# A change to a kernel

A Trainium2 kernel in raw Bass. Each change is traced through the code before it is run; then its result is given, and at the end why.

## The inputs

The reference program's inputs, by name, type and shape:

~~~text
x: float32 [8, 128, 512]
ctx_4096: float32 [8, 128, 512]
pos_BxS2: int32 [8, 128]
mask_BxSxS2_bk0: bool [8, 128, 128]
mask_Bx1x4096_ff1: float32 [8, 1, 512]
mask_BxSxS2_ik0: int32 [8, 128, 128]
L0_xattn_position_bias: float32 [32, 128, 128]
L0_xattn_ln_weight: float32 [512]
L0_xattn_w_q: float32 [4096, 512]
L0_xattn_w_k: float32 [4096, 512]
L0_xattn_w_v: float32 [4096, 512]
L0_xattn_w_out: float32 [512, 4096]
L0_ffn_W_base: float32 [512, 512]
L0_ffn_b_base: float32 [512]
L0_ffn_W_router: float32 [8, 512]
L0_ffn_b_router: float32 [8]
L0_ffn_lora_A: float32 [8, 512, 16]
L0_ffn_lora_B: float32 [8, 16, 512]
L1_xattn_Wq: float32 [64, 128]
L1_xattn_bq: float32 [64]
L1_xattn_Wk: float32 [64, 128]
L1_xattn_bk: float32 [64]
L1_xattn_Wv: float32 [64, 128]
L1_xattn_bv: float32 [64]
L1_xattn_Wo: float32 [128, 64]
L1_xattn_bo: float32 [128]
L1_ffn_weight: int8 [512, 512]
L1_ffn_weight_scales: float16 [512]
L1_ffn_bias: float16 [1, 512]
L2_xattn_Wq: float32 [512, 4096]
L2_xattn_Wk: float32 [512, 1024]
L2_xattn_Wv: float32 [512, 1024]
L2_xattn_Wo: float32 [4096, 512]
L2_ffn_w1: float32 [1376, 512]
L2_ffn_w2: float32 [1376, 512]
L2_ffn_w3: float32 [512, 1376]
L3_xattn_Wq: float32 [512, 4096]
L3_xattn_Wk: float32 [512, 1024]
L3_xattn_Wv: float32 [512, 1024]
L3_xattn_Wo: float32 [4096, 512]
L3_xattn_q_norm_w: float32 [128]
L3_xattn_k_norm_w: float32 [128]
L3_ffn_A_w: float32 [512, 512]
L3_ffn_B_w: float32 [512, 512]
L3_ffn_Wq_w: float32 [16, 512]
L3_ffn_keys: float32 [64, 16]
~~~

## The kernel

This version passes the check below. Parts that the changes do not touch are left out, as marked.

~~~python
import math
from contextlib import ExitStack
import numpy as np
import concourse.bass as bass
from concourse import mybir
F32 = mybir.dt.float32
F32R = mybir.dt.float32r
BF16 = mybir.dt.bfloat16
F16 = mybir.dt.float16
I32 = mybir.dt.int32
I8 = mybir.dt.int8
U8 = mybir.dt.uint8
# ... lines 13 to 15 left out
P = 128
NB = 8
D = 512
DC = D // P
NT = NB * P
BANK = 512
H = 32
HI, LO = 0, 1
# ... lines 24 to 32 left out
class Steps:
    def __init__(self, engine, sem, base=0):
        self.engine, self.sem, self.base, self.n = engine, sem, base, 0
# ... lines 36 to 38 left out
    def wait(self):
        self.engine.wait_ge(self.sem, self.base + self.n)
class Stage:
    def __init__(self, nc, name):
        self.nc, self.name, self.ctx, self.sems = nc, name, ExitStack(), []
# ... lines 44 to 47 left out
    def sb(self, name, shape, dt=F32):
        return self.ctx.enter_context(self.nc.sbuf_tensor(f"{self.name}_{name}", shape, dt))
# ... lines 50 to 55 left out
def mm3(nc, out, lhs, rhs, first=True, last=True):
    for i, (a, b) in enumerate(PASSES):
        ins = nc.tensor.matmul(out, lhs(a), rhs(b), start=first and i == 0, stop=last and i == 2)
    return ins
def load_stage(nc, x, ident, ctx_t, x_in, ident_in, ctxt_in):
    st = Stage(nc, "load")
# ... lines 62 to 64 left out
    with nc.Block() as block:
# ... lines 66 to 77 left out
        def _(dve):
            for c in range(DC):
                dve.wait_ge(hi_done, c + 1)
                nc.vector.tensor_tensor(ctx_t[:, LO, c, :], raw[:, c, :],
                                        ctx_t[:, HI, c, :].bitcast(F32), ALU.subtract).then_inc(lo_done, 1)
            dve.wait_ge(lo_done, DC)
    st.close()
class Norm:
    def __init__(self, st, space):
        space = space[:, 0:11 * NB].rearrange("p (i b) -> p i b", b=NB)
        self.stats = space[:, 0:6, :].rearrange("p i b -> p (i b)").rearrange("p (b i) -> p b i", i=6)
        self.mv = space[:, 6:8, :].rearrange("p i b -> p (i b)").rearrange("p (b i) -> p b i", i=2)
        self.var, self.rstd, self.half = space[:, 8, :], space[:, 9, :], space[:, 10, :]
        self.var_ready, self.rstd_ready = st.sem("var_ready"), st.sem("rstd_ready")
        self.half_set = st.sem("half_set")
# ... lines 93 to 109 left out
class TransposedNorm:
    def __init__(self, nc, st, x, ident, h_t, banks, space, h, lnw_in=None, h2=None, sq=None):
        self.nc, self.x, self.ident, self.h_t, self.lnw_in, self.h, self.h2, self.sq = nc, x, ident, h_t, lnw_in, h, h2, sq
        self.tp = [bank.rearrange("p (c n) -> p c n", c=DC) for bank in banks]
        self.norm = Norm(st, space)
        self.rms = lnw_in is not None
        self.src = h2 if self.rms else h
        self.h_ready, self.tp_ready, self.hi_done, self.lo_done, self.own = (
            st.sem(n) for n in ("h_ready", "tp_ready", "hi_done", "lo_done", "norm_own"))
        if self.rms:
            self.ssq, self.ms, self.r2, self.lnw = (space[:, (i + 11) * NB:(i + 11) * NB + n]
                                                    for i, n in enumerate((NB, NB, NB, DC)))
            self.lnw_loaded, self.ssq_ready, self.ms_ready, self.r2_ready, self.ln_ready = (
                st.sem(n) for n in ("lnw_loaded", "ssq_ready", "rms_ready", "r2_ready", "ln_ready"))
# ... lines 124 to 134 left out
    def on_vector(self, dve):
# ... lines 136 to 154 left out
        for b in range(NB):
# ... lines 156 to 158 left out
            hi = self.h_t[:, HI, :, b * P:(b + 1) * P].bitcast(F32)
# ... lines 160 to 176 left out
    def on_scalar(self, act):
# ... lines 178 to 186 left out
        for b in range(NB):
# ... lines 188 to 190 left out
            if self.rms:
                for c in range(DC):
                    ins = nc.scalar.activation(dst[:, c, :], tile[:, c, :], ACT.Copy, scale=self.lnw[:, c:c + 1])
# ... lines 194 to 196 left out
class Place:
    def __init__(self, g, per, n):
        self.before = g * per + n if n or not isinstance(g, int) else g * per
        self.through = g * per + (n + 1)
        self.slot = n % 2
        self.turn = g * (per // 2) + (n // 2 + 1)
# ... lines 203 to 211 stand in the diff
        self.vcols = self.kvh * P
        self.v_per = BANK // self.vcols
        self.v_tiles = NB * kvb // self.v_per
        self.s_tiles = NB * self.keys // BANK
        self.b_per_s = NB // self.s_tiles
    def q_keys(self, head):
        return [("q", head, 0), ("q", head, 1)]
    def k_keys(self):
        if self.qknorm:
            return [("kt", t) for t in range(4)]
        return [("k", h, half) for h in range(self.kvh) for half in range(2)]
    def v_keys(self):
        return [] if self.qknorm else [("v", t) for t in range(self.v_tiles)]
    def joint_keys(self, ss=()):
        kv, kt = [("kv", n) for n in range(8)], [("kt", t) for t in range(4)]
        return list(ss) + kv[0:4] + kt[0:1] + kv[4:6] + kt[1:2] + kv[6:8] + kt[2:3] + kt[3:4]
    def in_segment(self, j, last):
        return not (last and j + 2 >= self.hpg), not (last and j == self.hpg - 1), not last and j == self.hpg - 1
    def first_a(self):
        order = []
        for head in (0, 1):
            order += self.q_keys(head) + ([("ss", head)] if self.qknorm else [])
        return order + (self.joint_keys() if self.qknorm else self.k_keys() + self.v_keys())
    def segment_a(self, j, last=False):
        q_next, _, kv_next = self.in_segment(j, last)
        q = self.q_keys(j + 2) if q_next else []
        out = [("o", j, b) for b in range(NB)] if (j + 1) % self.out_every == 0 else []
# ... lines 239 to 272 left out
class Share:
    def __init__(self, first, sizes, left, at):
        self.first, self.sizes, self.left, self.at = first, sizes, left, at
        assert sum(map(sum, at.values())) == NF4_STEPS * len(sizes) and left <= sizes[0]
# ... lines 277 to 285 left out
class Rounding:
    SCALE = 2.0 ** 60
    zero = NF4_CODE.index(0.0)
    def __init__(self, nc, st, flat_in, rounded, share, groups):
        code = np.array(NF4_CODE, np.float32)
        bounds = ((code[:-1] + code[1:]) * np.float32(0.5)).astype(np.float32)
        above = np.nextafter(bounds, np.float32(np.inf))
        self.terms = [(float(above[i]), float(code[i])) if i < self.zero else (float(bounds[i]), float(code[i + 1]))
                      for i in range(15)]
        self.nc, self.flat_in, self.rounded, self.groups, self.share = nc, flat_in, rounded, groups, share
        self.sizes, self.per_group = share.sizes, sum(share.sizes)
        cols = self.sizes[0] * NF4_BLOCK
        self.w = st.sb("nf_w", [P, cols])
        self.t = st.sb("nf_t", [P, 2, cols], BF16)
        self.acc = st.sb("nf_acc", [P, cols])
        self.top = st.sb("nf_top", [P, self.sizes[0]])
        self.inv = st.sb("nf_inv", [P, self.sizes[0]])
        self.shifts = st.sb("nf_shifts", [P, 15])
        (self.loaded, self.stored, self.shifts_set, self.own, self.v_ready, self.t_ready, self.t_used, self.done) = (
            st.sem(n) for n in ("nf_loaded", "nf_stored", "nf_shifts_set", "nf_own", "nf_v_ready", "nf_t_ready",
                                "nf_t_used", "nf_done"))
    def piece(self, g, n, last):
        before = sum(self.sizes[:n])
# ... lines 309 to 313 left out
    def set_up_on_vector(self, dve):
        dve.sem_inc(self.t_used, 2)
        dve.sem_inc(self.done, 1)
    def load(self, act, column, blocks):
        cols = blocks * NF4_BLOCK
        act.dma_start(self.w[:, 0:cols], self.flat_in[:, bass.ds(column, cols)]).then_inc(self.loaded, 16)
# ... lines 320 to 323 left out
    def store(self, act, number, column, blocks):
        cols = blocks * NF4_BLOCK
        act.wait_ge(self.done, number + 2)
        act.dma_start(self.rounded[:, bass.ds(column, cols)], self.acc[:, 0:cols]).then_inc(self.stored, 16)
    def on_scalar(self, act, g, last, first, end):
        for step in range(first, end):
            n, i = step // NF4_STEPS, step % NF4_STEPS
            number, column, blocks = self.piece(g, n, last)
            m = g * (15 * len(self.sizes)) + (15 * n + i - 1)
            cols = blocks * NF4_BLOCK
# ... lines 334 to 348 left out
            act.wait_ge(self.t_used, m + 1)
            self.nc.scalar.activation(self.t[:, (15 * n + i - 1) % 2, 0:cols], self.w[:, 0:cols], ACT.Identity,
                                      bias=self.shifts[:, i - 1:i], scale=self.SCALE).then_inc(self.t_ready, 1)
    def on_vector(self, dve, g, last, first, end):
        nc = self.nc
        for step in range(first, end):
            n, i = step // NF4_STEPS, step % NF4_STEPS
            number, _, blocks = self.piece(g, n, last)
            m = g * (15 * len(self.sizes)) + (15 * n + i - 1)
            cols = blocks * NF4_BLOCK
# ... lines 359 to 375 left out
            if i == NF4_STEPS - 1:
                dve.wait_ge(self.t_used, m + 2)
# ... lines 378 to 389 left out
            else:
                dve.wait_ge(self.t_used, m + 2)
                ins = nc.vector.scalar_tensor_tensor(acc, t, c, acc, inner, outer)
            ins.then_inc(self.t_used, 1)
    def finish(self, act):
        act.wait_ge(self.stored, (len(self.sizes) * (self.groups - 1) + 2) * 16)
class SideSteps:
    def __init__(self, emit, engine, g, last):
        self.emit, self.engine, self.g, self.last, self.at = emit, engine, g, last, 0
# ... lines 399 to 403 left out
def attention_stage(nc, plan, x, ident, ctx_t, h_t, pieces_in, mask_in=None, bias_in=None, rope_sb=None, kq_norm_in=None,
                    nf4=None, lnw_in=None):
    st = Stage(nc, plan.name)
    hpg, keys, kvh, kvb = plan.hpg, plan.keys, plan.kvh, plan.kvb
    rope, qknorm = plan.rope, plan.qknorm
# ... lines 409 to 413 left out
    if qknorm:
        wkv = st.sb("wkv", [P, 2, DC, 2, P], F32R)
    else:
        wk = st.sb("wk", [P, kvh, 2, DC, P], F32R)
        wv = st.sb("wv", [P, 2, DC, kvh, P], F32R)
    early = Stage(nc, plan.name + "_norm")
    norm_space = [early.sb("space", [P, 15 * NB]), early.sb("h", [P, NB, D])]
# ... lines 421 to 431 stand in the diff
    total = st.sb("total", [P, 2, NB])
    inv = st.sb("inv", [P, 2, NB])
    if masked:
        neg = st.sb("neg", [P, NB, P], BF16)
        words = prob[:, 1, :, 0:mask_in.shape[2]].bitcast(I32)
        mask = words if mask_in.shape[2] == P else words.bitcast(U8)
        mask_loaded, s_used = st.sem("mask_loaded"), st.sem("s_used")
# ... lines 439 to 444 left out
    if rope:
        cos, sin = rope_sb
        rot = st.sb("rot", [P, 4, 2, BANK])
        rot_ready, rot_sum, rot_hi, rot_lo = (st.sem(n) for n in ("rot_ready", "rot_sum", "rot_hi", "rot_lo"))
    if qknorm:
        q2 = st.sb("q2", [P, NT])
# ... lines 451 to 457 left out
        half_ = st.sb("half", [P, NB])
        ones = st.sb("ones", [P, 1])
        kqw = st.sb("kqw", [P, 2])
        kw = st.sb("kw", [P, 1])
        kqw_loaded, sq_done, ms_ready, rs_ready, kn_ready = (
            st.sem(n) for n in ("kqw_loaded", "sq_done", "ms_ready", "rs_ready", "kn_ready"))
    pa = st.ps("pa", [P, 2, BANK])
    pscore = st.ps("pscore", [P, 2, BANK])
    ptr = st.ps("ptr", [P, 2, BANK])
    pout = st.ps("pout", [P, 2, BANK])
    raw_loaded = [st.sem("raw_loaded0"), st.sem("raw_loaded1")]
    (split_done, a_ready, a_hi, a_used, s_ready, shift_ready, exp_done, inv_ready, norm_done,
     t_ready, t_hi, t_used, o_ready, o_hi, o_used, own, pool_set, pool_own) = (st.sem(n) for n in (
# ... lines 471 to 480 left out
        steps = SideSteps(rounding.on_scalar if emit_name == "scalar" else rounding.on_vector, engine, g, last)
# ... lines 482 to 488 left out
    class Orders:
        def __init__(self, g=None, last=False):
            first = g is None
            self.a_keys = plan.first_a() if first else plan.a_order(last)
            w_keys = plan.first_w() if first else plan.w_order(last)
            at = 0 if first else g
            def places(keys, first_n, group_n):
                return {k: Place(at, group_n, i + (0 if first else first_n)) for i, k in enumerate(keys)}
            fa, ga = plan.first_a(), plan.a_order()
            self.a = places(self.a_keys, len(fa), len(ga))
            self.hi = places(plan.hi_of(self.a_keys), len(plan.hi_of(fa)), len(plan.hi_of(ga)))
            self.ms = places(plan.ms_of(self.a_keys), len(plan.ms_of(fa)), len(plan.ms_of(ga)))
            self.rot = places(plan.rot_of(self.a_keys), len(plan.rot_of(fa)), len(plan.rot_of(ga)))
            self.w = places(w_keys, n_first_w, n_group_w)
# ... lines 503 to 506 left out
    with nc.Block() as block:
        @block.sync
        def _(sp):
# ... lines 510 to 528 left out
            def group(g, last):
                w = Orders(g, last).w
                for j in range(hpg):
                    for key in plan.segment_w(j, last):
                        load_piece(w[key])
                    if biased and plan.in_segment(j, last)[0]:
                        sp.wait_ge(bias_ready, g * hpg + (j + 1))
# ... lines 536 to 538 left out
        def _(pool):
            def split_piece(key, place, steps):
                src = raw[:, place.slot, :]
# ... lines 542 to 545 left out
                if kind != "o":
                    src = src.rearrange("p (c n) -> p c n", c=DC)
                pool.wait_ge(raw_loaded[place.slot], place.turn * 16)
                pool.sem_inc(piece_seen, 1)
                steps.mark(nc.gpsimd.tensor_scalar(dst(HI), src, 1.0, 0.0, ALU.mult, ALU.add))
                steps.wait()
                nc.gpsimd.tensor_tensor(dst(LO), src, dst(HI).bitcast(F32), ALU.subtract).then_inc(split_done, 1)
# ... lines 553 to 569 left out
            def sum_rotated(key, place):
                tile = key[2] + (2 if key[0] == "k" else 0)
                pool.wait_ge(rot_ready, place.through)
                nc.gpsimd.tensor_tensor(rot[:, tile, 0, :], rot[:, tile, 0, :], rot[:, tile, 1, :],
                                        ALU.add).then_inc(rot_sum, 1)
            def inverse_root(key, place):
                pool.wait_ge(ms_ready, place.through)
                if key[0] == "ss":
                    src, dst = qms[:, key[1] % 2, :], qsc[:, key[1] % 2, :]
                    nc.gpsimd.tensor_tensor(dst, src, half_[:, :], ALU.pow).then_inc(rs_ready, 1)
                else:
                    src, dst = kms[:, key[1], :], krs[:, key[1], :]
                    nc.gpsimd.tensor_tensor(dst, src, half_[:, 0:4], ALU.pow).then_inc(rs_ready, 1)
            norm.on_gpsimd(pool)
            if qknorm:
# ... lines 585 to 587 left out
                nc.gpsimd.tensor_tensor(kw[:, :], kqw[:, 0:1], kqw[:, 1:2], ALU.mult).then_inc(pool_set, 1)
# ... lines 589 to 598 left out
            for key, place in o.w.items():
                if key == ("q", 2):
                    pool.wait_ge(a_ready, o.a["q", 0, 1].through)
# ... lines 602 to 612 left out
            def group(g, last):
                o = Orders(g, last)
                steps = Steps(pool, pool_own, g * n_group_w + n_first_w)
                for j in range(hpg):
# ... lines 617 to 624 left out
                    for n, key in enumerate(pieces + [None]):
# ... lines 626 to 632 left out
                        if key[0] == "o" and plan.out_every == 2 and j % 2 == 0:
                            if j > 0:
                                pool.wait_ge(a_ready, o.a["o", j - 1, NB - 1].through)
                            elif not (isinstance(g, int) and g == 0):
                                pool.wait_ge(a_ready, g * n_group_a + (n_first_a - len(plan.v_keys())))
                        if key[0] == "q" and j > 0:
                            pool.wait_ge(a_ready, o.a["q", j + 1, 1].through)
# ... lines 640 to 652 left out
        def _(pe):
            def tile_of_a(place):
                if place.filled:
                    pe.wait_ge(a_used, place.last_but_one)
# ... lines 657 to 677 left out
            def keys_and_values(o, key):
                out = tile_of_a(o.a[key])
                for i, src in enumerate((ctx_t, h_t)):
                    for c in range(DC):
                        ins = mm3(nc, out[:, i * 2 * P:(i + 1) * 2 * P], lambda p: src[:, p, c, key[1] * P:(key[1] + 1) * P],
# ... lines 683 to 690 left out
            def values(o):
                for key in plan.v_keys():
                    out = tile_of_a(o.a[key])
                    for i in range(plan.v_per):
                        n = key[1] * plan.v_per + i
                        b, src = n // kvb, (ctx_t, h_t)[n % kvb]
                        for c in range(DC):
                            ins = mm3(nc, out[:, i * plan.vcols:(i + 1) * plan.vcols],
                                      lambda p: src[:, p, c, b * P:(b + 1) * P],
                                      lambda p: wv[:, p, c, :, :], c == 0, c == DC - 1)
                    ins.then_inc(a_ready, 1)
            def score_tiles(slot, kv_head, head, tiles):
                for t in tiles:
                    if not (isinstance(head, int) and head * NS + t < 2):
# ... lines 705 to 713 stand in the diff
                flat = prob[:, j % 2, :, :].rearrange("p b k -> p (b k)")
                pe.wait_ge(t_used, head * NS + (t + 1))
                for i in range(4):
                    ins = nc.tensor.transpose(ptr[:, t % 2, i * P:(i + 1) * P],
                                              flat[:, t * BANK + i * P:t * BANK + (i + 1) * P], ident[:, :])
                ins.then_inc(t_ready, 1)
            def weighed(j, head, n):
                col = (j if plan.own_kv else 0) * P
                pe.wait_ge(o_used, head * 2 + (n + 1))
                for t in range(n * NS // 2, (n + 1) * NS // 2):
                    pe.wait_ge(t_used, head * NS + (t + 3))
                    for i in range(bps):
# ... lines 726 to 734 stand in the diff
                for b in batches:
                    out = tile_of_a(o.a["o", j, b])
                    for i in heads:
                        ins = mm3(nc, out, lambda p: ot[:, i % plan.out_every, p, b * P:(b + 1) * P],
                                  lambda p: wo[:, i % 2, p, :], i == heads[0], i == heads[-1])
                    ins.then_inc(a_ready, 1)
            def parts_ready(o, key):
                if rope:
                    pe.wait_ge(rot_lo, o.rot[key].through)
                else:
                    pe.wait_ge(a_used, o.a[key].through)
            norm.on_tensor(pe)
            o = Orders()
            if qknorm:
                pe.wait_ge(pool_set, n_set)
            for head in (0, 1):
                pe.wait_ge(split_done, o.w["q", head].through)
                query_half(o, head, 0)
                query_half(o, head, 1)
                if qknorm:
                    query_squares(o, head, 2 * (head + 1))
            pe.wait_ge(split_done, o.w["k", 0, kvh - 1].through)
            if qknorm:
                pe.wait_ge(split_done, o.w["v", 0, 0].through)
# ... lines 759 to 763 left out
            else:
# ... lines 765 to 767 left out
                pe.wait_ge(split_done, o.w["v", 0, kvh - 1].through)
                values(o)
            def group(g, last):
                o = Orders(g, last)
                for j in range(hpg):
# ... lines 773 to 776 left out
                    kv_head = (j + 1) % hpg if plan.own_kv else 0
# ... lines 778 to 781 left out
                    if j == 0:
                        pe.wait_ge(a_used, g * n_group_a + n_first_a)
                        if rope:
                            pe.wait_ge(rot_lo, g * n_group_rot + n_first_rot)
# ... lines 786 to 789 left out
                    if q_next:
                        pe.wait_ge(split_done, o.w["q", j + 2].through if j else g * n_group_w + n_first_w)
# ... lines 792 to 803 left out
                    else:
                        weighed(j, head, 1)
                        if kv_next:
                            pe.wait_ge(split_done, o.w["k", 1, kvh - 1].through)
# ... lines 808 to 814 left out
                    if qknorm and kv_next:
                        pe.wait_ge(split_done, o.w["v", 1, 0].through)
# ... lines 817 to 828 left out
                    if out_now:
                        pe.wait_ge(split_done, o.w["o", j].through)
# ... lines 831 to 840 left out
                    if kv_next and not qknorm:
                        pe.wait_ge(split_done, o.w["v", 1, kvh - 1].through)
# ... lines 843 to 845 left out
        def _(act):
            def hi(o, key, dst, **scale):
                act.wait_ge(a_ready, o.a[key].through)
                nc.scalar.activation(dst, pa[:, o.a[key].slot, :], ACT.Copy, **scale).then_inc(a_hi, 1)
            def query_hi(o, head, half):
                cols, key = slice(half * BANK, (half + 1) * BANK), ("q", head, half)
# ... lines 852 to 854 left out
                if qknorm:
                    act.wait_ge(a_ready, o.a[key].through)
                    nc.scalar.activation(q2[:, cols], pa[:, o.a[key].slot, :], ACT.Square).then_inc(sq_done, 1)
                hi(o, key, qt[:, head % 2, HI, cols])
            def rotated_hi(o, key, dst):
                tile = key[2] + (2 if key[0] == "k" else 0)
                act.wait_ge(rot_sum, o.rot[key].through)
# ... lines 862 to 868 left out
            def joint_hi(o, key):
# ... lines 870 to 873 left out
                act.wait_ge(a_ready, o.a[key].through)
                src = pa[:, o.a[key].slot, :].rearrange("p (i w n) -> p i w n", i=2, w=2)
                nc.scalar.activation(k2[:, n % 2], src[:, :, 0, :], ACT.Square)
                nc.scalar.activation(kn[:, n // 2 % 2, n % 2 * 2:n % 2 * 2 + 2, :], src[:, :, 0, :], ACT.Copy)
                nc.scalar.activation(v[:, HI, 2 * n:2 * n + 2, :], src[:, :, 1, :], ACT.Copy).then_inc(a_hi, 1)
            def values_hi(o, side=None):
                for key in plan.v_keys():
                    if side:
                        side("values", hpg - 1, len(plan.v_keys()))
                    blocks = slice(key[1] * plan.v_per, (key[1] + 1) * plan.v_per)
                    hi(o, key, v[:, HI, blocks, :].rearrange("p b n -> p (b n)"))
            def exps(slot, head, tiles):
                if masked:
                    act.wait_ge(shift_ready, head + 1)
                for t in tiles:
                    if not masked:
                        act.wait_ge(shift_ready, head * NS + (t + 1))
                    for i in range(bps):
                        b = t * bps + i
                        src, scale = prob[:, slot, b, :], plan.scale
                        if not masked:
                            src, scale = pscore[:, t % 2, i * keys:(i + 1) * keys], qsc[:, slot, b:b + 1]
                        ins = nc.scalar.activation(prob[:, slot, b, :], src, ACT.Exp, bias=shift[:, slot, b:b + 1],
                                                   scale=scale, accum_out=total[:, slot, b:b + 1])
                    if not masked or t == NS - 1:
                        ins.then_inc(exp_done, 1)
            def weight_hi(head, t):
                act.wait_ge(t_ready, head * NS + (t + 1))
                nc.scalar.activation(pt[:, t % 2, HI, :], ptr[:, t % 2, :], ACT.Copy).then_inc(t_hi, 1)
# ... lines 903 to 922 left out
            def group(g, last):
                o = Orders(g, last)
                side = side_steps(act, "scalar", g, last)
                for j in range(hpg):
# ... lines 927 to 956 left out
                    if q_next and (kv_next or not rope):
# ... lines 958 to 961 left out
                    if q_next and rope and not kv_next:
# ... lines 963 to 971 left out
                    if (j + 1) % plan.out_every == 0:
                        for _ in range(4):
                            side("outputs", j, 4)
                    if kv_next:
                        values_hi(o, side)
                if rounding and last:
                    side("rest", 0)
                    rounding.finish(act)
# ... lines 980 to 985 stand in the diff
                if scale is None:
                    nc.vector.tensor_tensor(dst, src, hi_part.bitcast(F32), ALU.subtract).then_inc(a_used, 1)
                else:
                    nc.vector.scalar_tensor_tensor(dst, src, scale, hi_part.bitcast(F32), ALU.mult,
                                                   ALU.subtract).then_inc(a_used, 1)
            def rotate(o, key):
                half = key[2]
                tile, cols = half + (2 if key[0] == "k" else 0), slice(half * BANK, (half + 1) * BANK)
                src = pa[:, o.a[key].slot, :]
                dve.wait_ge(a_ready, o.a[key].through)
                parts = o.rot[key[0], key[1], 0].before
                if not isinstance(parts, int) or parts:
                    dve.wait_ge(rot_lo, parts)
                nc.vector.tensor_tensor(rot[:, tile, 0, :], src, cos[:, cols], ALU.mult)
                nc.vector.tensor_tensor(rot[0:64, tile, 1, :], src[64:128, :], sin[0:64, cols], ALU.mult)
                ins = nc.vector.tensor_tensor(rot[64:128, tile, 1, :], src[0:64, :], sin[64:128, cols], ALU.mult)
                ins.then_inc(rot_ready, 1)
                dve.wait_ge(rot_ready, o.rot[key].through)
                dve.sem_inc(a_used, 1)
# ... lines 1005 to 1020 stand in the diff
                        rotate(o, key)
                for key in plan.k_keys():
# ... lines 1023 to 1040 stand in the diff
                    nc.vector.tensor_scalar(kms[:, t, :], kss[:, t, :], 1.0 / P, 1e-6, ALU.mult, ALU.add).then_inc(ms_ready, 1)
            def norm_keys(o, t):
                dve.wait_ge(rs_ready, o.ms["kn", t].through)
                nc.vector.tensor_tensor(kn[:, t % 2, :, :], kn[:, t % 2, :, :],
                                        krs[:, t, :, None].broadcast_to([P, 4, P]), ALU.mult).then_inc(kn_ready, 1)
            def values_lo(o, side=None):
# ... lines 1047 to 1055 stand in the diff
                        bs = slice(t * bps, (t + 1) * bps)
                        dve.wait_ge(s_ready, head * NS + (t + 1))
                        steps.mark(nc.vector.reduce_max(top[:, slot, bs], pscore[:, t % 2, :].rearrange("p (b k) -> p b k", k=keys), AX.X))
                        steps.wait()
                        nc.vector.scalar_tensor_tensor(shift[:, slot, bs], top[:, slot, bs], -1.0, qsc[:, slot, bs],
                                                       ALU.mult, ALU.mult).then_inc(shift_ready, 1)
# ... lines 1062 to 1064 left out
                for t in range(NS):
                    bs = slice(t * bps, (t + 1) * bps)
                    dve.wait_ge(s_ready, head * NS + (t + 1))
                    add = bias[:, bs, :] if biased else neg[:, bs, :]
                    nc.vector.tensor_tensor(prob[:, slot, bs, :], pscore[:, t % 2, :].rearrange("p (b k) -> p b k", k=keys),
# ... lines 1070 to 1075 left out
                nc.vector.tensor_scalar(shift[:, slot, :], top[:, slot, :], -plan.scale, None, ALU.mult).then_inc(shift_ready, 1)
            def inverse(slot, head, steps, halves=(0, 1)):
                if NS == 4:
                    for half in halves:
                        bs = slice(half * 4, half * 4 + 4)
# ... lines 1081 to 1083 left out
                dve.wait_ge(exp_done, head + 1)
                if not biased:
                    nc.vector.reciprocal(inv[:, slot, :], total[:, slot, :]).then_inc(inv_ready, 1)
                    return
                steps.mark(nc.vector.reciprocal(inv[:, slot, :], total[:, slot, :]))
                steps.wait()
# ... lines 1090 to 1097 stand in the diff
                nc.vector.tensor_tensor(ot[:, j % plan.out_every, LO, cols], pout[:, n, :],
                                        ot[:, j % plan.out_every, HI, cols].bitcast(F32),
                                        ALU.subtract).then_inc(o_used, 1)
            def add_output(o, j, batches):
                for b in batches:
                    dve.wait_ge(a_ready, o.a["o", j, b].through)
                    nc.vector.tensor_tensor(x[:, b, :], pa[:, o.a["o", j, b].slot, :], x[:, b, :],
                                            ALU.add).then_inc(a_used, 1)
            def query_scale(o, head):
                key = ("ss", head)
                dve.wait_ge(a_ready, o.a[key].through)
                nc.vector.tensor_scalar(qms[:, head % 2, :], pa[:, o.a[key].slot, 0:NB], P * 1e-6, None, ALU.add
                                        ).then_inc(ms_ready, 1)
                dve.wait_ge(ms_ready, o.ms[key].through)
                dve.sem_inc(a_used, 1)
            NORMED_AFTER = {("kv", 2): 0, ("kv", 4): 1, ("kv", 6): 2, ("kt", 2): 3}
            norm.on_vector(dve)
            dve.sem_inc(t_used, 2)
            dve.sem_inc(o_used, 2)
            if rounding:
                rounding.set_up_on_vector(dve)
            if masked or qknorm:
# ... lines 1120 to 1142 left out
            def group(g, last):
# ... lines 1144 to 1146 left out
                for j in range(hpg):
# ... lines 1148 to 1155 left out
                    if score_next and qknorm:
                        dve.wait_ge(rs_ready, o.ms["ss", j + 1].through if j else g * n_group_ms + n_first_ms)
# ... lines 1158 to 1209 left out
                    if out_now:
                        dve.wait_ge(a_used, o.a["o", j, 0].before)
# ... lines 1212 to 1233 left out
            dve.wait_ge(a_used, (NG - 1) * n_group_a + n_first_a + len(plan.a_order(True)))
# ... lines 1235 to 1237 left out
def rope_stage(nc, cos, sin, pos_in, iota_in, tables_in):
    st = Stage(nc, "rope")
# ... lines 1240 to 1248 left out
        st.sem(n) for n in ("loaded", "own", "split_done", "hot_ready", "made", "copied"))
    with nc.Block() as block:
# ... lines 1251 to 1258 left out
        def _(dve):
# ... lines 1260 to 1269 left out
            nc.vector.tensor_tensor(pair[:, LO, :, :, :], tab[:, :, :, :], pair[:, HI, :, :, :].bitcast(F32),
                                    ALU.subtract).then_inc(split_done, 1)
# ... lines 1272 to 1294 left out
def ffn0_stage(nc, x, ident, h_t, base_in, side_in, lora_b_in, b_base_in, b_router_in):
    st = Stage(nc, "f0")
# ... lines 1297 to 1324 left out
    with nc.Block() as block:
# ... lines 1326 to 1334 left out
        def _(pool):
# ... lines 1336 to 1342 left out
            nc.gpsimd.tensor_tensor(base[:, LO, :, :], raw[:, :, :], base[:, HI, :, :].bitcast(F32),
                                    ALU.subtract).then_inc(base_split, 1)
# ... lines 1345 to 1380 left out
        def _(dve):
# ... lines 1382 to 1430 left out
            for t in range(2):
                dve.wait_ge(tr_hi, t + 1)
                dst = gated[:, LO, 4 * t:4 * t + 4, :].rearrange("p b n -> p (b n)")
                hi = gated[:, HI, 4 * t:4 * t + 4, :].rearrange("p b n -> p (b n)")
# ... lines 1435 to 1447 left out
    st = Stage(nc, name)
# ... lines 1449 to 1463 left out
def patch_attention_stage(nc, x, h, ident, ctx_in, mask_in, wqk_in, wv_in, wo_in, bqk_in, flag_in, bv_in, bo_in):
    st = Stage(nc, "a1")
# ... lines 1466 to 1495 left out
    ptr = st.ps("ptr", [P, 2, BANK])
# ... lines 1497 to 1509 left out
    def wait(engine, sem, value):
        if not (isinstance(value, int) and value <= 0):
            engine.wait_ge(sem, value)
# ... lines 1513 to 1517 left out
        for slot in range(2):
# ... lines 1519 to 1524 left out
    with nc.Block() as block:
# ... lines 1526 to 1757 left out
        def _(dve):
# ... lines 1759 to 1773 left out
            def keys(b, slot, steps):
# ... lines 1775 to 1863 left out
def ffn1_stage(nc, x, h, ident_bf, weight_in, scales_in, bias_in):
    st = Stage(nc, "f1")
# ... lines 1866 to 1870 left out
    scale = st.sb("scale", [P, NB])
# ... lines 1872 to 1874 left out
    qt = st.sb("qt", [P, 2, DC, P], BF16)
# ... lines 1876 to 1945 left out
def ffn2_stage(nc, x, ident, h_t, rounded):
    st = Stage(nc, "f2")
# ... lines 1948 to 1951 left out
    cols = st.sb("cols", [P, 2, DC, P])
# ... lines 1953 to 1957 left out
    ptr = st.ps("ptr", [P, 2, BANK])
# ... lines 1959 to 1961 left out
    (tr_ready, tr_hi, tr_used, g_ready, silu_done, a_done, g_used, a_hi, a_lo, d_ready, d_used, own) = (
        st.sem(n) for n in ("tr_ready", "tr_hi", "tr_used", "g_ready", "silu_done", "a_done", "g_used",
                            "a_hi", "a_lo", "d_ready", "d_used", "own"))
# ... lines 1965 to 1967 left out
    with nc.Block() as block:
# ... lines 1969 to 1984 left out
        def _(pe):
# ... lines 1986 to 1995 left out
            for n, start in turns:
                pe.wait_ge(loaded[n % 2], (n // 2 + 1) * 48)
                for which in range(3):
# ... lines 1999 to 2001 left out
                    for c in range(DC):
                        src = rows[:, n % 2, which, c * P:(c + 1) * P] if which < 2 else cols[:, n % 2, c, :]
# ... lines 2004 to 2023 left out
        def _(act):
            norm.on_scalar(act)
            for n, start in turns:
                for which in range(3):
# ... lines 2028 to 2033 left out
                    nc.scalar.activation(tr_dst(n, which, HI), ptr[:, k % 2, :], ACT.Copy).then_inc(tr_hi, 1)
                for half in range(2):
# ... lines 2036 to 2043 left out
                    nc.scalar.activation(a[:, n % 2, HI, half * BANK:(half + 1) * BANK], a32[:, half, :],
                                         ACT.Copy).then_inc(a_hi, 1)
        @block.vector
        def _(dve):
# ... lines 2048 to 2055 left out
            for n, start in turns:
# ... lines 2057 to 2069 left out
                for half in range(2):
# ... lines 2071 to 2076 left out
                    dve.sem_inc(g_used, 1)
                    dve.wait_ge(a_hi, k + 1)
                    cols_ = slice(half * BANK, (half + 1) * BANK)
                    nc.vector.tensor_tensor(a[:, n % 2, LO, cols_], a32[:, half, :], a[:, n % 2, HI, cols_].bitcast(F32),
                                            ALU.subtract).then_inc(a_lo, 1)
# ... lines 2082 to 2086 left out
def ffn3_stage(nc, x, ident, h_t, a_in, b_in, router_in, keys_in):
    st = Stage(nc, "f3")
# ... lines 2089 to 2094 left out
    keys = st.sb("keys", [RD3, 2, E3], F32R)
# ... lines 2096 to 2108 left out
    ptr = st.ps("ptr", [P, 2, BANK])
# ... lines 2110 to 2116 left out
    with nc.Block() as block:
# ... lines 2118 to 2125 left out
        def _(pool):
            norm.on_gpsimd(pool)
            for i, (w, loaded, split) in enumerate(((wa, a_loaded, a_split), (wb, b_loaded, b_split))):
# ... lines 2129 to 2131 left out
                nc.gpsimd.tensor_tensor(w[:, LO, :, :], raw[:, i, :, :], w[:, HI, :, :].bitcast(F32),
                                        ALU.subtract).then_inc(split, 1)
# ... lines 2134 to 2192 left out
        def _(dve):
# ... lines 2194 to 2199 left out
            nc.vector.tensor_tensor(router[:, LO, :, :], raw_r[:, :, :], router[:, HI, :, :].bitcast(F32),
                                    ALU.subtract).then_inc(small_split, 1)
            nc.vector.tensor_tensor(keys[:, LO, :], raw_k[:, :], keys[:, HI, :].bitcast(F32), ALU.subtract).then_inc(small_split, 1)
            for half in range(2):
                dve.wait_ge(q_hi, half + 1)
                cols = slice(half * BANK, (half + 1) * BANK)
                nc.vector.tensor_tensor(q[:, LO, cols], pq[0:RD3, :], q[:, HI, cols].bitcast(F32), ALU.subtract).then_inc(q_lo, 1)
# ... lines 2207 to 2224 left out
            dve.sem_inc(shift_ready, 1)
# ... lines 2226 to 2245 left out
            for b in range(NB):
                dve.wait_ge(tr_hi, b + 1)
                nc.vector.tensor_tensor(zt[:, b % 2, LO, :, :].rearrange("p c t -> p (c t)"), ptr[:, b % 2, :],
                                        zt[:, b % 2, HI, :, :].rearrange("p c t -> p (c t)").bitcast(F32),
                                        ALU.subtract).then_inc(tr_used, 1)
# ... lines 2251 to 2256 left out
def store_stage(nc, x, out):
    st = Stage(nc, "store")
    stored = st.sem("stored")
    with nc.Block() as block:
        @block.sync
        def _(sp):
            sp.dma_start(out.rearrange("b t d -> t b d"), x[:, :, :]).then_inc(stored, 16)
            sp.wait_ge(stored, 16)
# ... lines 2265 to 2271 stand in the diff
    out = []
    for key in plan.all_w():
        kind, n = key[0], key[1]
        if kind == "q":
            out.append(columns(wq_t, n % H))
        elif kind == "o":
            out.append(wo_t[n * P:(n + 1) * P, :])
        else:
            out.append(columns(wk_t if kind == "k" else wv_t, n * plan.kvh + key[2]))
# ... lines 2281 to 2288 left out
def program(nc, ins, out):
    rounded = nc.dram_tensor("nf4_rounded", (P, NF4_BLOCKS * NF4_BLOCK), F32, kind="Internal").ap()
    rounded_rows = rounded.rearrange("p n -> (p n)").rearrange("(r c) -> r c", c=D)
    with ExitStack() as ctx:
        def sb(name, shape, dt=F32):
            return ctx.enter_context(nc.sbuf_tensor(name, shape, dt))
        x = sb("x", [P, NB, D])
        ident = sb("ident", [P, P])
        ctx_t = sb("ctx_t", [P, 2, DC, NT], F32R)
        load_stage(nc, x, ident, ctx_t, ins["x"], ins["ident"], ins["ctxt"])
        with nc.sbuf_tensor("h_t0", [P, 2, DC, NT], F32R) as h_t:
# ... lines 2300 to 2317 left out
        with nc.sbuf_tensor("h_t1", [P, 2, DC, NT], F32R) as h_t:
# ... lines 2319 to 2361 left out
    arrays, ins = {}, {}
    for name, a in host_layout({k: np.asarray(v) for k, v in inputs.items()}).items():
        arrays[f"in_{name}"] = np.ascontiguousarray(a)
        ins[name] = nc.dram_tensor(f"in_{name}", a.shape, mybir.dt.from_np(a.dtype), kind="ExternalInput").ap()
# ... lines 2366 to 2368 left out
~~~

## The check

Each version is built for the chip and then run in the instruction-level simulator with its race detector on. The run must end, and the outputs must be finite and agree with the reference within bounds. A version can fail by a data race, a semaphore race, a deadlock, NaN or inf, wrong values, a read of memory that it has not written, or a refusal by the build. The simulator fills memory that was never written with NaN and refuses most reads of bytes that still belong to an earlier tile.

## Change 1, to the kernel above

~~~diff
--- before.py
+++ after.py
@@ -203,9 +203,11 @@
         self.filled = n >= 2 or not isinstance(g, int) or g > 0
         self.last_but_one = g * per + (n - 1) if self.filled else None
 class Plan:
-    def __init__(self, name, hpg, own_kv=False, kvb=1, rope=False, qknorm=False, out_every=2, scale=1.0):
+    def __init__(self, name, hpg, own_kv=False, kvb=1, rope=False, qknorm=False, out_every=2, scale=1.0,
+                 whole_scores=True):
         self.name, self.hpg, self.own_kv, self.kvb = name, hpg, own_kv, kvb
         self.rope, self.qknorm, self.out_every, self.scale = rope, qknorm, out_every, scale
+        self.whole_scores = whole_scores
         self.groups = H // hpg
         self.kvh = hpg if own_kv else 1
         self.keys = kvb * P
@@ -421,11 +423,13 @@
     if lnw_in is not None:
         norm_space += [lnw_in, early.sb("h2", [P, NB, D]), early.sb("sq", [P, 2, D])]
     early.ctx.close()
-    qt = st.sb("qt", [P, 2, 2, NT], F32R)
-    kt = st.sb("kt", [P, kvh, 2, NB * keys], F32R)
-    v = st.sb("v", [P, 2, NB * kvb, plan.vcols], F32R)
+    whole = plan.whole_scores
+    score_parts, score_dt = (1, F32) if whole else (2, F32R)
+    qt = st.sb("qt", [P, 2, score_parts, NT], score_dt)
+    kt = st.sb("kt", [P, kvh, score_parts, NB * keys], score_dt)
+    v = st.sb("v", [P, 1, NB * kvb, plan.vcols])
     prob = st.sb("prob", [P, 2, NB, keys])
-    pt = st.sb("pt", [P, 2, 2, BANK], F32R)
+    pt = st.sb("pt", [P, 2, 1, BANK])
     ot = st.sb("ot", [P, plan.out_every, 2, NT], F32R)
     top = st.sb("top", [P, 2, NB])
     shift = st.sb("shift", [P, 2, NB])
@@ -705,9 +709,13 @@
                         pe.wait_ge(s_free, head * NS + (t - 1))
                     for i in range(bps):
                         b = t * bps + i
-                        ins = mm3(nc, pscore[:, t % 2, i * keys:(i + 1) * keys],
-                                  lambda p: qt[:, slot, p, b * P:(b + 1) * P],
-                                  lambda p: kt[:, kv_head, p, b * keys:(b + 1) * keys])
+                        out = pscore[:, t % 2, i * keys:(i + 1) * keys]
+                        if whole:
+                            ins = nc.tensor.matmul(out, qt[:, slot, HI, b * P:(b + 1) * P],
+                                                   kt[:, kv_head, HI, b * keys:(b + 1) * keys], start=True, stop=True)
+                        else:
+                            ins = mm3(nc, out, lambda p: qt[:, slot, p, b * P:(b + 1) * P],
+                                      lambda p: kt[:, kv_head, p, b * keys:(b + 1) * keys])
                     ins.then_inc(s_ready, 1)
             def transpose(j, head, t):
                 pe.wait_ge(norm_done, head * 2 + (t * 2 // NS + 1))
@@ -726,9 +734,9 @@
                         b = t * bps + i
                         for s in range(kvb):
                             cols = slice((i * kvb + s) * P, (i * kvb + s + 1) * P)
-                            ins = mm3(nc, pout[:, n, (b % 4) * P:(b % 4 + 1) * P],
-                                      lambda p: v[:, p, b * kvb + s, col:col + P],
-                                      lambda p: pt[:, t % 2, p, cols], s == 0, s == kvb - 1)
+                            ins = nc.tensor.matmul(pout[:, n, (b % 4) * P:(b % 4 + 1) * P],
+                                                   v[:, HI, b * kvb + s, col:col + P], pt[:, t % 2, HI, cols],
+                                                   start=s == 0, stop=s == kvb - 1)
                 ins.then_inc(o_ready, 1)
             def output_tiles(o, j, batches):
                 heads = range(j - plan.out_every + 1, j + 1)
@@ -980,6 +988,9 @@
             body(act, group)
         @block.vector
         def _(dve):
+            def whole_used(o, key):
+                dve.wait_ge(a_hi, o.hi[key].through)
+                dve.sem_inc(a_used, 1)
             def lo(o, key, dst, hi_part, scale=None):
                 dve.wait_ge(a_hi, o.hi[key].through)
                 src = pa[:, o.a[key].slot, :]
@@ -1005,16 +1016,21 @@
             def rotated_lo(o, key, dst, hi_part):
                 tile = key[2] + (2 if key[0] == "k" else 0)
                 dve.wait_ge(rot_hi, o.rot[key].through)
+                if whole:
+                    dve.sem_inc(rot_lo, 1)
+                    return
                 nc.vector.tensor_tensor(dst, rot[:, tile, 0, :], hi_part.bitcast(F32), ALU.subtract).then_inc(rot_lo, 1)
             def query_lo(o, head, half):
                 if rope:
                     rotate(o, ("q", head, half))
+                elif whole:
+                    whole_used(o, ("q", head, half))
                 else:
                     cols = slice(half * BANK, (half + 1) * BANK)
                     lo(o, ("q", head, half), qt[:, head % 2, LO, cols], qt[:, head % 2, HI, cols])
             def rotated_query_lo(o, head, half):
                 cols = slice(half * BANK, (half + 1) * BANK)
-                rotated_lo(o, ("q", head, half), qt[:, head % 2, LO, cols], qt[:, head % 2, HI, cols])
+                rotated_lo(o, ("q", head, half), qt[:, head % 2, score_parts - 1, cols], qt[:, head % 2, HI, cols])
             def keys_lo(o, side=None):
                 if rope:
                     for key in plan.k_keys():
@@ -1023,18 +1039,22 @@
                     if side:
                         side("keys", hpg - 1, len(plan.k_keys()))
                     cols = slice(key[2] * BANK, (key[2] + 1) * BANK)
-                    (rotated_lo if rope else lo)(o, key, kt[:, key[1], LO, cols], kt[:, key[1], HI, cols])
+                    if whole and not rope:
+                        whole_used(o, key)
+                    else:
+                        (rotated_lo if rope else lo)(o, key, kt[:, key[1], score_parts - 1, cols], kt[:, key[1], HI, cols])
             def joint_lo(o, key, steps):
                 n = key[1]
                 if key[0] == "kt":
                     cols = slice(n * BANK, (n + 1) * BANK)
-                    lo(o, key, kt[:, 0, LO, cols], kt[:, 0, HI, cols], kw[:, :])
+                    if whole:
+                        whole_used(o, key)
+                    else:
+                        lo(o, key, kt[:, 0, LO, cols], kt[:, 0, HI, cols], kw[:, :])
                     return
                 dve.wait_ge(a_hi, o.hi[key].through)
                 steps.mark(nc.vector.reduce_sum(kss[:, n // 2, n % 2 * 2:n % 2 * 2 + 2], k2[:, n % 2], AX.X))
-                src = pa[:, o.a[key].slot, :].rearrange("p (i w n) -> p i w n", i=2, w=2)
-                nc.vector.tensor_tensor(v[:, LO, 2 * n:2 * n + 2, :], src[:, :, 1, :],
-                                        v[:, HI, 2 * n:2 * n + 2, :].bitcast(F32), ALU.subtract).then_inc(a_used, 1)
+                dve.sem_inc(a_used, 1)
                 if n % 2 == 1:
                     t = n // 2
                     steps.wait()
@@ -1047,9 +1067,7 @@
                 for key in plan.v_keys():
                     if side:
                         side("values", hpg - 1, len(plan.v_keys()))
-                    blocks = slice(key[1] * plan.v_per, (key[1] + 1) * plan.v_per)
-                    lo(o, key, v[:, LO, blocks, :].rearrange("p b n -> p (b n)"),
-                       v[:, HI, blocks, :].rearrange("p b n -> p (b n)"))
+                    whole_used(o, key)
             def shifts(slot, head, tiles, steps):
                 if not masked:
                     for t in tiles:
@@ -1090,8 +1108,7 @@
                 nc.vector.tensor_tensor(inv[:, slot, :], inv[:, slot, :], valid[:, slot, :], ALU.mult).then_inc(inv_ready, 1)
             def weight_lo(head, t):
                 dve.wait_ge(t_hi, head * NS + (t + 1))
-                nc.vector.tensor_tensor(pt[:, t % 2, LO, :], ptr[:, t % 2, :], pt[:, t % 2, HI, :].bitcast(F32),
-                                        ALU.subtract).then_inc(t_used, 1)
+                dve.sem_inc(t_used, 1)
             def weighed_lo(j, head, n):
                 dve.wait_ge(o_hi, head * 2 + (n + 1))
                 cols = slice(n * BANK, (n + 1) * BANK)
@@ -2265,7 +2282,7 @@
     st.close()
 PLAN0 = Plan("a0", hpg=2, own_kv=True)
 PLAN2 = Plan("a2", hpg=4, rope=True)
-PLAN3 = Plan("a3", hpg=4, kvb=2, qknorm=True)
+PLAN3 = Plan("a3", hpg=4, kvb=2, qknorm=True, whole_scores=False)
 def pieces(plan, wq_t, wk_t, wv_t, wo_t):
     def columns(w, n):
         return w[:, n * P:(n + 1) * P].reshape(DC, P, P).transpose(1, 0, 2).reshape(P, D)
~~~

### Trace

1. Hunks in order, no judgement.
   - Plan gains `whole_scores`, default True.
   - Allocations: `qt` and `kt` get one F32 part when whole, `v` becomes [P,1,..] F32, `pt` [P,2,1,BANK] F32.
   - `score_tiles`: one matmul per block when whole, into `pscore`.
   - `weighed`: one matmul per block of `v` and `pt`, into `pout`.
   - New `whole_used`: wait on `a_hi`, then `dve.sem_inc(a_used, 1)`.
   - `rotated_lo`: when whole, `sem_inc(rot_lo, 1)` instead of a subtraction.
   - `query_lo` and `keys_lo` use `whole_used`; `rotated_query_lo` and `keys_lo` index `score_parts - 1`.
   - `joint_lo`: the V subtraction is replaced by `dve.sem_inc(a_used, 1)`.
   - `values_lo`: `whole_used` in every plan.
   - `weight_lo`: `sem_inc(t_used, 1)` only.
   - PLAN3 sets `whole_scores=False`.

2. Shapes and space. HI is 0, so every whole tensor is indexed at part 0. `score_parts - 1` is 0 or 1, inside both forms. For PLAN3 `qt` and `kt` keep two F32R parts. `v` and `pt` halve, so space only shrinks.

3. Are the new matmuls legal and fed? `qt`/`kt` are both F32 when whole, and `v`/`pt` are both F32 always. Each output is at most 512 fp32 columns in one bank: `keys` is 128 in a0 and a2, and `weighed` writes 128. Start and stop form one group per block, and in a3 `s == 0` starts and `s == 1` adds. Blocks sharing a bank are finished one after another in disjoint columns, so a later start's bit clearing cannot spoil an unfinished sum. The ACT copies write part HI of each operand. Values are no coarser than three split passes. This closes.

4. `weight_lo`. Does the PE read `pt` too early? `dve.wait_ge(t_hi, head*NS+t+1)` follows the completed ACT copy, and only then does `t_used` rise. The only printed increments of `t_used` are the initial `sem_inc(t_used, 2)` and this one, both on the DVE sequencer. The count keeps its order: head 0, t=0 gives 3, t=1 gives 4. The PE waits for t+3, so this closes.

5. `rotated_lo`, whole. `rot_hi` has completed when `rot_lo` rises, and ACT has written the operand. In a2 every `rot_lo` increment is now a sequencer one. `rotate` still reads `rot_lo` before reuse. Closed.

6. `whole_used` against the other increments of `a_used`. `add_output` keeps
   `nc.vector.tensor_tensor(x[:, b, :], pa[...], x[:, b, :], ALU.add).then_inc(a_used, 1)`,
   which fires on completion in the engine. `whole_used` increments the same semaphore from the sequencer. The Trainium skill's PSUM page states that a sequencer-only instruction waits only for earlier ones to be dispatched, not completed. Can the sequencer increment overtake an engine one?

7. Counts for a0 (hpg=2, kvh=2). `vcols`=256, `v_per`=2, `v_tiles`=4. First order: 4 q + 4 k + 4 v = 12 tiles. A full group: 4 q, 4 k, 8 o, 4 v = 20. The pool's wait on `n_first_a - len(plan.v_keys())`, and the PE's split waits (k, then o, then v), put values last. In group 0 outputs are thus tiles 20..27 and values 28..31. The start is quiet: tiles 0..11 are all `whole_used`, only sequencer increments, giving 1..12.

8. The boundary. PE fills output tile 27 (b=7, slot 1) and increments `a_ready`. For value tile 28 (slot 0), `tile_of_a` waits `last_but_one` = 27, met once tiles 0..26 are released. It does not need tile 27. ACT copies tile 28 and raises `a_hi`. On DVE, the add for tile 27 has been issued, then `whole_used` for tile 28 waits only on `a_hi`. Apart from the rounding steps that `side` emits in between, whose waits on `t_used` are not traced here, nothing in that chain PE → ACT → DVE includes completion of the tile 27 add. Unless those waits cover the add, the sequencer may raise `a_used` from 27 to 28 while that add is still pending.

9. What reads that 28? PE's `tile_of_a` for tile 29 (slot 1) waits for `a_used >= 28`, intended to mean tile 27 is released. Unless the add is ordered first, it can be met by the tile 27 add or by the `sem_inc` for tile 28. If the latter, PE writes slot 1 of `pa` while DVE reads it. Before the change the values' increments were attached to DVE tensor instructions behind the add on a strict FIFO, so the count could not skip it.

10. Does a neighbouring wait close it? The printed `dve.wait_ge(a_used, o.a["o", j, 0].before)` precedes the outputs and waits for 20, not 28. The final `dve.wait_ge(a_used, ...)` comes at the end. Lines 1212 to 1233 are left out, but the diff adds no wait there and the old code needed none. The old mixed sites show the contrast: `rotate` waits `rot_ready` and `query_scale` waits `ms_ready` before their `sem_inc(a_used, 1)`, each raised by a preceding DVE instruction, so both drain earlier adds. `whole_used` has no such wait. a2's `values_lo` after its outputs has the same form.

11. `joint_lo` in a3. `reduce_sum` reads `k2[:, n % 2]`, and then `sem_inc(a_used, 1)` fires without its completion. For n=0, the release lets PE refill the slot for kv 2, and ACT then squares into `k2[:, 0]`. Does n=1 protect it? `steps.wait()` at n=1 comes after both increments, so it does not hold back the release. Formerly the subtraction's increment followed `reduce_sum` in the FIFO. Lines 870 to 873 are unseen and could hold a wait; on printed lines this is an unordered write after read. Also `lo` for kt 0 increments on completion just before the sequencer increment for kv 4, the same mix as step 8. a3 runs after a0.

12. Weighing. No capacity, legality or numeric fault was found, and no wait cycle: every count is still reached. The first likely fault is in a0, group 0, at the change from outputs to values: unless the rounding steps' waits order them, engine and sequencer increments of `a_used` are unordered, and the PE's wait for 28 can be met by either. A detector should name the semaphore first. The resulting `pa` overlap and a3's `k2` overlap are the data-race reading of the same faults, ranked second. The forecast is a semaphore race.

Verdict before the run: it fails with a semaphore race (chance of passing: 12 in 100).

### Result

The version failed with a data race.

~~~text
RaceCondition: Single-core race (core 0)
WRITE(a0_norm_h2) without proper synchronization with prior op READ(a0_prob) which is Pool instruction #9, but this WRITE is only synchronized with Pool instructions through #8.
Prior Instruction I-228 :  PL TensorScalarPtr wait:S[a0_mask_loaded]>=16 out=[dt.bfloat16@a0_neg_set:[[1024, 128], [1, 1024]]] in=[dt.uint8@a0_prob_set+4096:[[8192, 128], [512, 8], [1, 128]], 0, -1000000000000000000000000000000] op0=AluOpType.is_equal reverse0=False op1=AluOpType.mult reverse1=False apply_transpose=False is_tensor_scalar_addr=False is_scalar_tensor_tensor=False is_tensor_tensor_scan=False negate_second_output=False  update:S[a0_pool_set]++1
Current Instruction I-1705 : DVE TensorScalarPtr out=[dt.float32@a0_norm_h2_set+2560:[[4096, 128], [1, 512]]] in=[dt.float32@a0_norm_h_set+2560:[[4096, 128], [1, 512]], dt.float32@a0_norm_space_set+109:[[120, 128], [1, 1]]] op0=AluOpType.mult reverse0=False op1=AluOpType.bypass reverse1=False apply_transpose=False is_tensor_scalar_addr=False is_scalar_tensor_tensor=False is_tensor_tensor_scan=False negate_second_output=False  update:S[a0_h_ready]++1
~~~

## Trying a fix

DVE's norm write to `a0_norm_h2`, block 5, is unordered with Pool's mask read through `a0_prob`. `early.ctx.close()` hands the norm's space to the tensors allocated next. Per partition, it is 480 bytes of `space`, 16384 each for `h` and `h2`, 4096 for `sq`: 37344. Before the change a0's `qt`, `kt` and `v` took 49152, so `prob` lay beyond. The halved allocations take 24576. Slot 1 of `prob` then starts at 28672, inside block 5 of `h2`, 27104 to 29152, while `mask` already occupies it during the norm. A repair must keep `prob` past 37344. Allocating `ot`, 16384 bytes used only after weighing, ahead of it starts `prob` at 40960 without more space. In a2 this restores 32768; a3 was already clear at 40960.

~~~diff
--- before.py
+++ after.py
@@ -429,7 +429,7 @@
     kt = st.sb("kt", [P, kvh, score_parts, NB * keys], score_dt)
     v = st.sb("v", [P, 1, NB * kvb, plan.vcols])
+    ot = st.sb("ot", [P, plan.out_every, 2, NT], F32R)
     prob = st.sb("prob", [P, 2, NB, keys])
     pt = st.sb("pt", [P, 2, 1, BANK])
-    ot = st.sb("ot", [P, plan.out_every, 2, NT], F32R)
     top = st.sb("top", [P, 2, NB])
     shift = st.sb("shift", [P, 2, NB])
~~~

The mask now lies outside the norm's space in a0, and the tensors over that space are first written after the norm's results have passed through the PE. The total is unchanged. The new run gets past the norm, so it can expose what the first message hid: the `a_used` increments of steps 8 and 9, or the `k2` reuse of step 11. Those suspected hazards remain and make a second failure slightly more likely than a pass. Chance of passing: 42 in 100.

The patched version failed with a data race.

~~~text
RaceCondition: Single-core race (core 0)
WRITE(a3_q2) without proper synchronization with prior op READ(a3_q2) which is DVE instruction #2902, but this WRITE is only synchronized with DVE instructions through #2901.
Prior Instruction I-13754 : DVE TensorReduce wait:S[a3_a_hi]>=5 out=[dt.float32@a3_kss_set:[[16, 128], [1, 2]]] in=[dt.float32@a3_q2_set:[[1024, 128], [128, 2], [1, 128]]] op=AluOpType.add axis=AxisListType.X  update:S[a3_own]++1
Current Instruction I-13243 : ACT Activation wait:S[a3_a_ready]>=9 out=[dt.float32@a3_q2_set:[[1024, 128], [1, 256]]] in=[dt.float32@a3_pa_set:[[1024, 128], [256, 2], [1, 128]], 0, 1, 0] func=ActivationFunctionType.Square 
~~~

### A second try, on top of the first

The `a0_norm_h2` race is gone and its cause held; a fault it hid, step 11's `k2` reuse, now shows. The message calls that space `a3_q2`. The prior read, waiting `a_hi` 5, is the reduction of kv 0 after four query halves. The write, waiting `a_ready` 9, is ACT's square for kv 2: six q and ss tiles, then three kv tiles. PE fills kv 2's tile at `a_used` 7, kv 0's release. Change 1 replaced the subtraction's increment, queued behind `reduce_sum`, with `dve.sem_inc(a_used, 1)`, which waits only for `a_hi`. Release must follow the reduction's completion. The reduction already increments `own` through `steps.mark`, so `steps.wait()` belongs before every release. The later wait for odd n then has nothing left to cover.

~~~diff
--- before.py
+++ after.py
@@ -1055,8 +1055,8 @@
                 dve.wait_ge(a_hi, o.hi[key].through)
                 steps.mark(nc.vector.reduce_sum(kss[:, n // 2, n % 2 * 2:n % 2 * 2 + 2], k2[:, n % 2], AX.X))
+                steps.wait()
                 dve.sem_inc(a_used, 1)
                 if n % 2 == 1:
                     t = n // 2
-                    steps.wait()
                     nc.vector.tensor_scalar(kms[:, t, :], kss[:, t, :], 1.0 / P, 1e-6, ALU.mult, ALU.add).then_inc(ms_ready, 1)
             def norm_keys(o, t):
~~~

Completion of the reduction now precedes `a_used` 7, the PE's refill, `a_ready` 9 and ACT's overwrite. The same holds for each later kv tile, and earlier DVE adds or `lo` subtractions drain with it. Both `kss` halves are still complete before `kms` is computed. No count changes and no wait cycle appears. What remains is a possible hazard in the left-out parts of a3 or in `whole_used`, which this run did not report, so a pass is likely. Chance of passing: 83 in 100.

The patched version passed the check.

Both reported races are cured, but the patched version was not run on a chip. All halved operands stay. For even n, DVE gives up dispatching past an unfinished reduction.

The first try's "must keep `prob` past 37344" is too strong. In a0 the mask lies in slot 1 of `prob` alone, and a norm that waited for the mask's last read before it wrote those bytes would be ordered as well. What must stay apart, in place or by order, is the staged mask and scratch still in use. `whole_used` still mixes sequencer increments with engine ones on `a_used`. At the change from outputs to values the rounding steps that `side` emits in between order them: each waits on `t_used` for the step before it, and the first of those steps follows the last add.

## Why change 1 failed

Two rules decide the case. Bytes of a closed stage may be given to a later buffer only while the two uses are ordered. Before the change, placement alone visibly protected the mask. A release must also come after the last read that it stands for. Formerly the subtraction's increment stood behind `reduce_sum` in VectorE's queue, which the Trainium skill's PSUM page calls strict FIFO. Both rules come from the messages and the code.

A chip is exposed too: the Trainium skill's overview calls unsynced concurrent access to the same memory a real hazard. The mask, the norm or the key statistics could be corrupted, depending on timing.

The trace in hindsight. Step 2 stopped short at "`v` and `pt` halve, so space only shrinks." That holds for the total, but the step never asked which released bytes the buffers behind the smaller ones now cover. Step 12 kept the gap with "No capacity, legality or numeric fault was found". Its forecast of a semaphore race was wrong: both failing runs reported data races. It also placed the first fault at group 0's change from outputs to values, while the reported one lies earlier, between the mask's set-up and the norm. `early.ctx.close()` above the allocations and the mask's view of `prob[:, 1]` showed what to add up.

Steps 6 to 10 predicted a semaphore race on `a_used`. Step 10's "the old code needed none" does not show that no wait stands in the left-out lines 1212 to 1233. The patched version keeps `whole_used` unchanged and the check accepted it, which settles nothing about a chip.

Step 11 was right, and the first try's run confirmed it once a0's race was gone. Its doubt about a wait in lines 870 to 873 is answered: none that orders the reuse stood there. The wait moved in front of the release also covers that step's mix of kt 0 and kv 4, since `lo` for kt 0 stands earlier in the same strict FIFO.

To carry over. When a change shrinks buffers allocated over a released stage's scratch, recompute each later buffer's byte range and check any that is loaded or read early, such as a mask staged in `prob`, against scratch still in use. When it replaces an engine instruction's increment by a sequencer one, find every earlier access whose bytes that count releases, and see that its completion still comes before the increment, by a wait if nothing else orders it.
